# A change to a kernel

A Trainium2 kernel in raw Bass. Each change is traced through the code before it is run; then its result is given, and at the end why.

## The inputs

From the reference program:

~~~python
kernel_name = 'mk_prb_d1_jaxref_r8_114a4e'
~~~

The reference program's inputs, by name, type and shape:

~~~text
L0_attn_x: float32 [4, 512, 256]
L0_attn_wq: float32 [256, 2048]
L0_attn_w_down: float32 [256, 128]
L0_attn_w_up: float32 [128, 4096]
L0_attn_wo: float32 [2048, 256]
L0_ffn_gate_w: float32 [8, 256]
L0_ffn_w1: float32 [8, 256, 176]
L0_ffn_w2: float32 [8, 176, 256]
L0_ffn_w3: float32 [8, 256, 176]
L0_ffn_sw1: float32 [256, 176]
L0_ffn_sw2: float32 [176, 256]
L0_ffn_sw3: float32 [256, 176]
~~~

## The kernel

This version passes the check below. Parts that the changes do not touch are left out, as marked.

~~~python
from contextlib import ExitStack
import concourse.bass as bass
import numpy as np
from concourse import mybir
B, T, D = 4, 512, 256
H, DH, DL = 16, 128, 128
E, HID, TOP_K = 8, 176, 2
ROUTED_SCALE = 2.5
ROPE_BASE = 10000.0
EPS = 1e-5
SCALE = DH ** -0.5
P = 128
KD = D // P
NT = T // P
TT = B * NT
PAIRS = H // 2
HIDDEN = (E + 1) * HID
HTILES = -(-HIDDEN // P)
FPAIRS = -(-HTILES // 2)
# ... lines 20 to 25 stand in the diff
DX = D + 2
GROUPS = TT // 2
RTILES = (TOP_K * B * T + E * (P - 1)) // P
# ... lines 29 to 55 left out
def moe_attention_kernel(nc, x_d, attn_d, ffn_d, wdown_d, gate_d, cos_d, sin_d, mask_d, ident_d,
                         iota_d, sel_d, out_d):
    with ExitStack() as ctx:
        def sb(name, shape, dt=F32):
            return ctx.enter_context(nc.sbuf_tensor(name, shape, dt))
        def ps(name, shape):
            return ctx.enter_context(nc.psum_tensor(name, shape, F32))
        def sem(name):
            return ctx.enter_context(nc.semaphore(name))
# ... lines 65 to 67 left out
        acc = sb("acc", [P, TT, D])
# ... lines 69 to 76 left out
        mask = sb("mask", [P, T])
# ... lines 78 to 86 left out
        wt = sb("wt", [P, 2, FCOLS], F32R)
        wa_hi = sb("wa_hi", [P, 2, WUV], F32R)
# ... lines 89 to 96 stand in the diff
        paired_at = nc.sbuf_base
        xn = sb("xn", [P, TT, DX])
# ... lines 99 to 121 left out
        pick = sb("pick", [P, TOP_K, TT, E])
# ... lines 123 to 127 left out
        before = sb("before", [P, P], BF16)
# ... lines 129 to 135 left out
        s_bank = [ps(f"scores{i}", [P, T]) for i in range(2)]
# ... lines 137 to 140 left out
        out_bank = [ps(f"out_acc{i}", [P, 2, D]) for i in range(2)]
        ld_x0 = [sem(f"ld_first{i}") for i in range(NT)]
        ld_x, ld_const = [sem(f"ld_x{b}") for b in range(B)], sem("ld_const")
        ld_table, ld_a = sem("ld_table"), sem("ld_a")
        ld_up = sem("ld_up")
        ld_raw, st_part = sem("ld_raw"), [sem(f"st_part{n}") for n in range(3)]
        ld_xs, st_y = [sem(f"ld_xs{i}") for i in range(2)], [sem(f"st_y{i}") for i in range(2)]
        ld_w13, ld_w2 = sem("ld_w13"), sem("ld_w2")
        st_zsum = sem("st_zsum")
        st_zero, st_rows, ld_rows = sem("st_zero"), sem("st_rows"), [sem(f"ld_rows{g}") for g in range(GROUPS)]
        st_out = sem("st_out")
        stats, var_ok, std_ok = sem("stats"), sem("var_ok"), sem("std_ok")
        inv_step = sem("inv_step")
        xn_ok, xt_ok, xhi_ok, xlo_ok = sem("xn_ok"), sem("xt_ok"), sem("xhi_ok"), sem("xlo_ok")
        wd_hi_ok, wd_lo_ok = sem("wd_hi_ok"), sem("wd_lo_ok")
        ct_ok, cthi_ok, ctlo_ok = sem("ct_ok"), sem("cthi_ok"), sem("ctlo_ok")
        c_ok, clo_ok = sem("c_ok"), sem("clo_ok")
        tanh_ok = sem("tanh_ok")
        route_step, chosen_ok, rank_ok, rcopy_ok, place_ok = (sem("route_step"), sem("chosen_ok"), sem("rank_ok"),
                                                              sem("rcopy_ok"), sem("place_ok"))
        const_ok, zero_ok = sem("const_ok"), sem("zero_ok")
        ids_ok, ids2_ok, home_ok = sem("ids_ok"), sem("ids2_ok"), sem("home_ok")
        weights_ok = sem("weights_ok")
        wa_hi_ok, wa_lo_ok = sem("wa_hi_ok"), sem("wa_lo_ok")
        m_ok, m_hi_ok, m_lo_ok = sem("m_ok"), sem("m_hi_ok"), sem("m_lo_ok")
        pool_lo_ok = sem("pool_lo_ok")
        part_hi_ok, part_lo_ok = sem("part_hi_ok"), sem("part_lo_ok")
        sh_hi_ok, sh_lo_ok = sem("sh_hi_ok"), sem("sh_lo_ok")
        proj_ok, swap_ok = sem("proj_ok"), sem("swap_ok")
# ... lines 170 to 175 stand in the diff
        fx_ok, xshi_ok, xslo_ok = sem("fx_ok"), sem("xshi_ok"), sem("xslo_ok")
        hu_ok, th_ok, gated_ok, g_ok = sem("hu_ok"), sem("th_ok"), sem("gated_ok"), sem("g_ok")
        gt_ok, ghi_ok, glo_ok = sem("gt_ok"), sem("ghi_ok"), sem("glo_ok")
        y_ok, yev_ok, ysh_ok, yadd_ok = sem("y_ok"), sem("yev_ok"), sem("ysh_ok"), sem("yadd_ok")
        N_CONST, N_TABLE = 4, 3
        wd_hi = m_hi[:, 1, 0:KD * GX].rearrange("p (k n) -> p k n", k=KD)
        wd_lo = m_lo[:, 1, 0:KD * GX].rearrange("p (k n) -> p k n", k=KD)
        wd_r = probs[:, 1, 0:D].rearrange("p (k n) -> p k n", k=KD)
# ... lines 184 to 189 stand in the diff
        zeros = u_lo[:, 0:DX].bitcast(F32)
        route_t = route_m[:, 0:40 * E].rearrange("p (t e) -> p t e", e=E)
# ... lines 192 to 199 left out
        def exists(m):
            return 0 <= m < SLOTS
        def where(m):
            return (m // 8) % 2, (m % 8) // 2, m % 2
        def prep(s):
            q, r = s // 8 + 1, s % 8
            return (q, r) if s >= 0 and q < PAIRS else (None, None)
        def projections(s):
            q, r = prep(s)
            return 1 if s == 1 else q if r == 2 and q > 1 else None
        def ffn_tile(s):
            return s - F_AT if F_AT <= s <= F_LAST else None
# ... lines 212 to 232 left out
        def last_head(g, s):
            return max(m for m in range(s - 1) if where(m)[1] == g // 2)
        def groups_added(b):
            return 1 + max(ADD_ORDER.index(g) for g in (2 * b, 2 * b + 1))
        def moves_rows(s):
# ... lines 238 to 243 stand in the diff
            return 4 * (m - m % 2) + 2 * (j + 1) if paired(m) else 4 * m + j + 1
        def d_count(m, h):
            return 2 * (m - m % 2) + 2 * h + m % 2 + 1 if paired(m) else 2 * m + h + 1
        def pt_of(m, part):
            return pt_two[:, m % 2, part, :] if m >= PAIRS_FROM else (pt_hi, pt_lo)[part][:, :]
        y_bank = out_bank[1][:, :, :]
# ... lines 250 to 252 left out
        def u_parts_of(m):
            if m < SLOTS - 1:
                return ((0, T, u_bank, 4 * m + 4),)
            return (0, T // 2, u_bank, 4 * m + 2), (T // 2, T, s_bank[0], 4 * m + 4)
# ... lines 257 to 262 left out
        def _(sp):
# ... lines 264 to 281 left out
            for b in range(B):
# ... lines 283 to 285 left out
                if b == 0:
# ... lines 287 to 290 left out
                    sp.dma_start(raw_a[:, :], attn_d[0]).then_inc(ld_a, 16)
            sp.dma_start(cos_t[:, :], cos_d).then_inc(ld_table, 16)
            sp.dma_start(sin_t[:, :], sin_d).then_inc(ld_table, 16)
            sp.dma_start(mask[:, :], mask_d).then_inc(ld_table, 16)
# ... lines 295 to 301 left out
            def zero_sums():
                sp.dma_start(ys_d[1:].rearrange("(t p) d -> p t d", p=P),
                             mask[:, 0:D].unsqueeze(1).to_broadcast([P, 1 + TT, D])).then_inc(st_zsum, 16)
            def attn_weights(q):
# ... lines 306 to 308 left out
                sp.dma_start(raw_a[:, :], attn_d[q]).then_inc(ld_a, 16)
# ... lines 310 to 391 left out
            for b in (0, 2, 1):
                sp.wait_ge(add_ok, NT * (SLOTS - 8 + 2 * b + 2))
# ... lines 394 to 396 left out
            for h in range(2):
                sp.wait_ge(add_ok, NT * SLOTS - 2 + 2 * h)
# ... lines 399 to 403 left out
        def _(pe):
# ... lines 405 to 412 left out
            def value_output(bank):
                for hp in range(2):
                    last = pe.matmul(bank[:, hp * D:hp * D + D], raw_a[:, WUV + hp * DL:WUV + hp * DL + DL],
                                     raw_a[:, WO + hp * D:WO + hp * D + D], start=True, stop=True)
                last.then_inc(m_ok, 1)
# ... lines 418 to 434 left out
            def ranks():
                pe.wait_ge(chosen_ok, 1)
                pe.wait_ge(add_ok, 2)
# ... lines 438 to 443 left out
            for k in range(KD):
                x_rows(0, k, s_bank[k])
            pe.wait_ge(ld_a, 16)
            value_output(f_bank[:, :])
            def project(m, which):
                if not exists(m):
                    return
                par, b, hp = where(m)
# ... lines 452 to 472 left out
            def scores(m, i):
                if not exists(m):
                    return
                k = NT - 1 - i
                if k == 0:
                    for which in range(2):
                        pe.wait_ge(rhi_ok[which], m + 1)
# ... lines 480 to 485 stand in the diff
            def transposes(m, j):
                if not exists(m):
# ... lines 488 to 492 left out
                if late(m) and (j or late(m - 1)):
                    if not late(m - 1) and j == 1:
                        pe.wait_ge(yev_ok, RTILES)
                    pe.wait_ge(ptlo_ok, 4 * m + j - 1)
                else:
                    need(pe, ptlo_ok, 4 * m + j)
# ... lines 499 to 503 left out
            def weighted(m, j):
                if not exists(m):
# ... lines 506 to 510 left out
                pe.wait_ge(ptlo_ok, 4 * m + j + 1)
                _, b, _ = where(m)
                t, at = NT * b + j, PT_AT[j] - j * P
                for a, z, bank, done in u_parts_of(m):
                    first = max(a, j * P)
                    if first < z:
                        last = product(bank[:, first - a:z - a],
                                       [((c_hi[:, t, :], c_lo[:, t, :]), (pt_of(m, 0)[:, at + first:at + z],
# ... lines 519 to 532 stand in the diff
                        c = slice(PT_AT[j] + first - j * P, PT_AT[j] + q + T // 2 - j * P)
                        last = product(bank[:, :, first - q:T // 2],
                                       [((c_hi[:, t, :], c_lo[:, t, :]), (pt_two[:, :, 0, c], pt_two[:, :, 1, c]))],
# ... lines 536 to 541 stand in the diff
                    pe.wait_ge(ulo_ok, a + 1 + h)
                if hp == h == 0:
                    pe.wait_ge(m_lo_ok, m // 8 + 1)
                    if m % 8 == 2 and m // 8 + 1 < PAIRS:
                        pe.wait_ge(m_lo_ok, m // 8 + 2)
                pe.wait_ge(add_ok, 2 * (d_count(m, h) - 1))
                c = slice(hp * D, hp * D + D)
                hi, lo = ((u_hi[:, :], u_lo[:, :]), (ux[:, 0, :], ux[:, 1, :]))[h]
                for n in range(2):
                    t = slice((2 * hp + n) * P, (2 * hp + n + 1) * P)
# ... lines 552 to 557 stand in the diff
                par, b, hp = where(m)
                if h == 0 or m == SLOTS - 1:
# ... lines 560 to 569 left out
                need(pe, add_ok, NT * m if paired(m - 1) else NT * (m - 1) + 2 * h + 2)
                c = slice(hp * D, hp * D + D)
                for n in range(2):
                    t = slice((2 * h + n) * P, (2 * h + n + 1) * P)
                    last = product(out_bank[h][:, n, :], [((u_hi[:, t], u_lo[:, t]), (m_hi[:, par, c], m_lo[:, par, c]))],
# ... lines 575 to 581 left out
            def sorted_rows(f):
                t = routed(f)
                if t is None:
                    return
                bank_free(f)
                pe.wait_ge(ld_xs[t % 2], 16 * (t // 2 + 1))
                for k in range(KD):
                    last = pe.transpose(f_bank[:, k * P:k * P + P], xs[:, t % 2, k * P:k * P + P], ident[:, :])
                last.then_inc(fx_ok, 1)
            def hidden(f):
# ... lines 592 to 607 left out
            def hidden_rows(f):
                if f is None:
                    return
                pe.wait_ge(g_ok, f + 1)
                for c in range(2):
                    last = pe.transpose(f_bank[:, c * P:c * P + P], g[:, c * P:c * P + P], ident[:, :])
                last.then_inc(gt_ok, 1)
            def expert_output(f):
# ... lines 616 to 651 left out
            for s in range(-LEAD, SLOTS):
                if late(s):
                    scores(s + 1, 0)
                    transposes(s, 3)
                    weighted(s, 0)
                    project(s + 3, 1)
                    scores(s + 2, 3)
                    weighted(s, 1)
                    transposes(s + 1, 0)
                    weighted(s, 2)
                    weighted(s, 3)
                    transposes(s + 1, 1)
                    scores(s + 2, 2)
                    project(s + 4, 0)
                    scores(s + 2, 1)
                    transposes(s + 1, 2)
                    head_output(s, 0)
# ... lines 669 to 708 stand in the diff
                hidden_rows(f)
                if s == -LEAD:
                    pe.wait_ge(wd_lo_ok, 2)
                    latent(0, latent_bank)
                project(s + 4, 0)
                if s == -LEAD:
                    for k in range(KD):
                        x_rows(1, k, s_bank[k])
                    latent_rows(0)
# ... lines 718 to 732 stand in the diff
        def _(ac):
            def m_parts(p_count, parity, bank):
                ac.wait_ge(m_ok, p_count)
                ac.activation(m_hi[:, parity, :], bank, ACT.Copy).then_inc(m_hi_ok, 1)
# ... lines 737 to 759 left out
            for k in range(KD):
                x_high(0, k, s_bank[k])
            ac.wait_ge(ld_a, 16)
            ac.activation(wa_hi[:, 0, :], raw_a[:, 0:WUV], ACT.Copy).then_inc(wa_hi_ok, 1)
            m_parts(1, 0, f_bank[:, :])
# ... lines 765 to 784 left out
            def swap(m, which):
                if not exists(m):
                    return
                ac.wait_ge(proj_ok, 2 * m + which + 1)
                need(ac, rot_ok[which], m)
                for half in range(2):
                    last = ac.activation(swapped[64 * half:64 * half + 64, which, :],
                                         qk_bank[64 - 64 * half:128 - 64 * half, :], ACT.Copy)
                last.then_inc(swap_ok, 1)
            def rot_parts(m, which):
                if not exists(m):
                    return
                ac.wait_ge(rot_ok[which], m + 1)
                need(ac, score_ok, 4 * (m - 1))
                ac.activation(qk_hi[:, m % 2, which, :], rot[:, which, :], ACT.Copy).then_inc(rhi_ok[which], 1)
            def exps(m, i):
                if not exists(m):
                    return
                k = NT - 1 - i
                ac.wait_ge(max_ok, 4 * m + k + 1)
                if k == 0:
                    need(ac, pt_ok, 4 * (m - 1))
                    need(ac, rsum_ok, m - 3)
                n = (i + 1) * P
                ac.activation(probs[:, m % 2, PR_AT[i]:PR_AT[i] + n], s_bank[i % 2][:, 0:n], ACT.Exp,
                              bias=nbias[:, m % 2, i:i + 1], scale=-1.0,
                              accum_out=sums[:, m % 4, i:i + 1]).then_inc(exp_ok, 1)
            def pt_parts(m, j):
                if not exists(m):
                    return
                if m == PAIRS_FROM and j == 0:
                    ac.wait_ge(st_rows, 16 * TOP_K * TT)
                if m - 2 >= PAIRS_FROM:
                    ac.wait_ge(w_ok, w_count(m - 2, j))
                elif m >= PAIRS_FROM:
                    ac.wait_ge(w_ok, w_count(PAIRS_FROM - 1, NT - 1))
                elif m > 0:
# ... lines 822 to 825 left out
            def u_parts(m):
                if not exists(m):
                    return
                need(ac, d_ok, 2 * m)
# ... lines 830 to 837 stand in the diff
                    ac.wait_ge(d_ok, 2 * a)
                ac.wait_ge(w_ok, w_count(a, (1, 3)[x]))
                if x:
                    ac.activation(ux[:, 0, :], x_bank.rearrange("p a n -> p (a n)"), ACT.Copy).then_inc(uhi_ok, 1)
                else:
                    ac.activation(u_hi[:, :], y_bank.rearrange("p a n -> p (a n)"), ACT.Copy).then_inc(uhi_ok, 1)
            def sorted_parts(f):
                t = routed(f)
                if t is None:
                    return
                need(ac, hu_ok, f)
                ac.wait_ge(fx_ok, t + 1)
                ac.activation(xs_hi[:, :], f_bank[:, 0:D], ACT.Copy).then_inc(xshi_ok, 1)
            def tanh(f):
                if f is None:
                    return
                need(ac, gated_ok, f)
                ac.wait_ge(hu_ok, f + 1)
                ac.activation(th[:, :], f_bank[:, 0:HID], ACT.Tanh, scale=0.5).then_inc(th_ok, 1)
            def g_parts(f):
# ... lines 858 to 868 left out
            def result(f):
                t = routed(f)
                if t is None:
                    return
                need(ac, st_y[t % 2], 16 * (t // 2))
                ac.wait_ge(y_ok, f + 1)
                ac.wait_ge(home_ok, t + 1)
                ac.activation(ysb[:, t % 2, :], f_bank[:, 0:D], ACT.Copy,
                              scale=share[:, t % 4:t % 4 + 1]).then_inc(yev_ok, 1)
            def weights(s):
                q, r = prep(s)
                if projections(s):
                    q = projections(s)
                    need(ac, proj_ok, 16 * (q - 1))
                    ac.wait_ge(ld_a, 16 * (q + 1))
                    ac.activation(wa_hi[:, q % 2, :], raw_a[:, 0:WUV], ACT.Copy).then_inc(wa_hi_ok, 1)
                if r == 3:
                    need(ac, d_ok, 16 * (q - 1))
                    m_parts(q + 1, q % 2, out_bank[0][:, :, :].rearrange("p n d -> p (n d)"))
            for s in range(-LEAD, SLOTS):
                if late(s):
                    pt_parts(s, 2)
                    exps(s + 1, 1)
                    pt_parts(s, 3)
                    exps(s + 1, 0)
                    swap(s + 3, 1)
                    rot_parts(s + 3, 0)
                    pt_parts(s + 1, 0)
                    u_parts(s)
                    exps(s + 2, 3)
                    pt_parts(s + 1, 1)
                    rot_parts(s + 3, 1)
                    exps(s + 2, 2)
# ... lines 902 to 926 stand in the diff
                rot_parts(s + 3, 1)
                pt_parts(s + 1, 1)
# ... lines 929 to 933 left out
                swap(s + 4, 0)
                if s == -LEAD:
                    for k in range(KD):
                        x_high(1, k, s_bank[k])
# ... lines 938 to 940 left out
                elif b is not None:
# ... lines 942 to 947 left out
        def _(pool):
# ... lines 949 to 954 left out
            pool.tensor_scalar(iota_e[:, :], iota[:, :], 1.0, -float(E), ALU.mult, ALU.add).then_inc(const_ok, 1)
            for n in range(2):
                pool.tensor_scalar(steps_r[:, n, :], iota[:, :], float(P), float(n * E * P), ALU.mult,
                                   ALU.add).then_inc(const_ok, 1)
            for n in range(5):
                pool.tensor_scalar(steps_t[:, n, :], iota[:, :], 1.0, float(n * E), ALU.mult,
                                   ALU.add).then_inc(const_ok, 1)
# ... lines 962 to 984 left out
            def rotate(m, which):
                if not exists(m):
                    return
                pool.wait_ge(cosm_ok[which], m + 1)
                pool.wait_ge(sinm_ok[which], m + 1)
                pool.tensor_tensor(rot[:, which, :], rot[:, which, :], swapped[:, which, :],
                                   ALU.add).then_inc(rot_ok[which], 1)
            def rot_parts(m, which):
                if not exists(m):
                    return
                pool.wait_ge(rhi_ok[which], m + 1)
                pool.tensor_tensor(qk_lo[:, m % 2, which, :], rot[:, which, :], f32(qk_hi[:, m % 2, which, :]),
                                   ALU.subtract).then_inc(rlo_ok[which], 1)
# ... lines 998 to 1010 left out
            def result_home(f):
# ... lines 1012 to 1019 left out
                pool.indirect_dma_start(out=ys_d,
                                        out_offset=bass.IndirectOffsetOnAxis(ap=home[:, t % 4:t % 4 + 1], axis=0),
                                        in_=ysb[:, t % 2, :], in_offset=None,
                                        compute_op=ALU.add).then_inc(st_y[t % 2], 16)
# ... lines 1024 to 1032 left out
            def add_routed(group, s):
                pool.wait_ge(ld_rows[group], 16)
                pool.wait_ge(add_ok, NT * (last_head(group, s) + 1))
                a = acc[:, 2 * group:2 * group + 2, :]
                pool.tensor_tensor(a, a, results[:, 2 * group:2 * group + 2, :], ALU.add).then_inc(yadd_ok, 1)
            for s in range(-LEAD, SLOTS):
# ... lines 1039 to 1077 left out
                if s == -LEAD + 1:
                    pool.tensor_scalar(before[:, :], mask[:, T - P:T], -1.0, None, ALU.is_lt).then_inc(const_ok, 1)
        @block.vector
        def _(ve):
# ... lines 1082 to 1103 left out
            def guarded(b):
                ve.wait_ge(inv_step, b + 1)
                t = slice(NT * b, NT * b + NT)
                ve.tensor_scalar(rstd[:, 0, t], mv[:, t, 1], EPS, None, ALU.add).then_inc(var_ok, 1)
# ... lines 1108 to 1138 left out
            def m_parts(p_count, parity, bank):
                ve.wait_ge(m_hi_ok, p_count)
                ve.tensor_tensor(m_lo[:, parity, :], bank, f32(m_hi[:, parity, :]),
                                 ALU.subtract).then_inc(m_lo_ok, 1)
# ... lines 1143 to 1164 left out
            def row_ids():
# ... lines 1166 to 1169 left out
                ve.tensor_scalar(xn[:, :, D], steps_r[:, :, :].rearrange("p n e -> p (n e)"), first_id[:, 0:1],
                                 float(P), ALU.add, ALU.add).then_inc(ids_ok, 1)
# ... lines 1172 to 1183 left out
            def route_pick(k):
# ... lines 1185 to 1190 left out
                else:
                    ve.tensor_tensor(chosen[:, :].rearrange("p (t e) -> p t e", e=E), pick[:, 0, :, :],
                                     pick[:, 1, :, :], ALU.add).then_inc(chosen_ok, 1)
# ... lines 1194 to 1212 left out
            def place_starts():
                for to, of, d in ((1, 0, 1), (2, 1, 2), (1, 2, 4)):
                    step(ve.tensor_tensor(tiles_of[:, to, E:2 * E], tiles_of[:, of, E:2 * E],
                                          tiles_of[:, of, E - d:2 * E - d], ALU.add))
                step(ve.tensor_tensor(tiles_of[:, 2, E:2 * E], ends, tiles_of[:, 0, E:2 * E], ALU.subtract))
                step(ve.scalar_tensor_tensor(out=work[:, :, :],
                                             in0=tiles_of[:, 2, E:2 * E].unsqueeze(1).to_broadcast(all_t),
                                             scalar=float(P), in1=rank, op0=ALU.mult, op1=ALU.add))
            def place_rows():
                for k in range(TOP_K):
                    last = ve.tensor_tensor(pick[:, k, :, :], pick[:, k, :, :], work[:, :, :], ALU.mult)
                step(last)
                for k in range(TOP_K):
                    last = ve.tensor_reduce(tsum[:, k, :], pick[:, k, :, :], AX.X, ALU.add)
                step(last)
                ve.tensor_copy(place[:, :, :], tsum[:, :, :]).then_inc(place_ok, 1)
            def place_owners():
# ... lines 1230 to 1232 left out
                step(ve.tensor_reduce(owner_f, route_t, AX.X, ALU.add))
                ve.tensor_scalar(owner[:, :], owner_f, float(E - 1), None, ALU.min).then_inc(place_ok, 1)
            def cos_product(m, which):
                if not exists(m):
                    return
                ve.wait_ge(swap_ok, 2 * m + which + 1)
                need(ve, rlo_ok[which], m)
                ve.tensor_tensor(rot[:, which, :], qk_bank[:, :], cos_t[:, :], ALU.mult).then_inc(cosm_ok[which], 1)
            def rotate(m, which):
                if not exists(m):
                    return
                ve.wait_ge(cosm_ok[which], m + 1)
                ve.wait_ge(sinm_ok[which], m + 1)
                ve.tensor_tensor(rot[:, which, :], rot[:, which, :], swapped[:, which, :],
                                 ALU.add).then_inc(rot_ok[which], 1)
            def row_max(m, i):
                if not exists(m):
                    return
# ... lines 1251 to 1257 stand in the diff
                    return
                ve.wait_ge(exp_ok, 4 * m + NT)
                ve.reciprocal(rsum[:, m % 4, :], sums[:, m % 4, :]).then_inc(rsum_ok, 1)
            def pt_parts(m, j):
                if not exists(m):
                    return
                ve.wait_ge(pthi_ok, 4 * m + j + 1)
                n = T - j * P
                c = slice(PT_AT[j], PT_AT[j] + n)
                ve.tensor_tensor(pt_of(m, 1)[:, c], turn_bank(m, j)[:, 0:n], f32(pt_of(m, 0)[:, c]),
                                 ALU.subtract).then_inc(ptlo_ok, 1)
            def u_parts(m):
                if not exists(m):
                    return
                if m == 0:
                    ve.wait_ge(st_zero, 16 * 3)
# ... lines 1274 to 1287 stand in the diff
                b = where(m)[1]
                ve.wait_ge(d_ok, d_count(m, h))
                ve.wait_ge(rsum_ok, m + 1)
                need(ve, add_ok, steps["adds"] - (0 if paired(m) else 2))
# ... lines 1292 to 1294 left out
                for n in range(2):
                    i = 2 * h + n
                    a = acc[:, NT * b + i, :]
                    bank = out_bank[0 if paired(m) else h]
                    ve.scalar_tensor_tensor(out=a, in0=bank[:, n, :], scalar=rsum[:, m % 4, i:i + 1], in1=a,
                                            op0=ALU.mult, op1=ALU.add).then_inc(add_ok, 1)
# ... lines 1301 to 1308 left out
            def sorted_parts(f):
                t = routed(f)
                if t is None:
                    return
                ve.wait_ge(xshi_ok, t + 1)
                ve.tensor_tensor(xs_lo[:, :], f_bank[:, 0:D], f32(xs_hi[:, :]), ALU.subtract).then_inc(xslo_ok, 1)
            def gate_h(f):
                if f is None:
                    return
                ve.wait_ge(th_ok, f + 1)
                need(ve, g_ok, f)
                ve.scalar_tensor_tensor(out=gated[:, :], in0=th[:, :], scalar=1.0, in1=f_bank[:, 0:HID],
                                        op0=ALU.add, op1=ALU.mult).then_inc(gated_ok, 1)
            def gate_up(f):
                if f is None:
                    return
                ve.wait_ge(gated_ok, f + 1)
                need(ve, gt_ok, f)
                last = ve.tensor_tensor(g[:, 0:HID], gated[:, :], f_bank[:, HID:UP], ALU.mult)
                if routed(f) is not None:
                    last = ve.tensor_tensor(g[:, P + HALF:P + HALF + REST], gated[:, P:HID],
                                            f_bank[:, HID + P:UP], ALU.mult)
                last.then_inc(g_ok, 1)
            def g_parts(f):
                if f is None:
                    return
                ve.wait_ge(ghi_ok, f + 1)
                ve.tensor_tensor(g_lo[:, :], f_bank[:, 0:2 * P], f32(g_hi[:, :]), ALU.subtract).then_inc(glo_ok, 1)
            def add_shared(f):
# ... lines 1338 to 1340 left out
                need(ve, add_ok, steps["adds"])
                a = acc[:, f, :]
                ve.scalar_tensor_tensor(out=a, in0=f_bank[:, 0:D], scalar=0.5, in1=a, op0=ALU.mult,
                                        op1=ALU.add).then_inc(ysh_ok, 1)
# ... lines 1345 to 1352 stand in the diff
                    row_max(s + 2, 3)
                    cos_product(s + 3, 1)
                    pt_parts(s + 1, 0)
                    u_parts(s)
                    row_max(s + 2, 2)
                    invert_sums(s + 1)
                    pt_parts(s + 1, 1)
                    row_max(s + 2, 1)
                    add_head(s, 0)
# ... lines 1362 to 1375 stand in the diff
                if s == PICK_AT:
                    route_scores()
# ... lines 1378 to 1385 left out
                if s == PLACE_AT + 1:
                    place_starts()
# ... lines 1388 to 1404 stand in the diff
                if sums_keys(s):
                    rotate(s + 3, 1)
# ... lines 1407 to 1430 stand in the diff
                cos_product(s + 4, 0)
                if s == -LEAD:
                    for k in range(KD):
                        x_low(1, k, s_bank[k])
# ... lines 1435 to 1443 left out
def _pairs_of_heads(wq, w_up, wo):
    halves = np.concatenate([np.arange(0, DH, 2), np.arange(1, DH, 2)])
    blob = np.zeros((PAIRS, P, ATTN_COLS), wq.dtype)
    q = wq.reshape(KD, P, PAIRS, 2, DH)[..., halves]
    blob[:, :, WQ:WK] = q.transpose(2, 1, 0, 3, 4).reshape(PAIRS, P, -1)
    kv = w_up.reshape(DL, PAIRS, 2, 2, DH)
    blob[:, :, WK:WUV] = kv[:, :, :, 0, :][..., halves].transpose(1, 0, 2, 3).reshape(PAIRS, P, -1)
# ... lines 1451 to 1465 left out
def _constants():
# ... lines 1467 to 1470 left out
    mask = np.zeros((P, T), np.float32)
# ... lines 1472 to 1501 left out
~~~

## The check

Each version is built for the chip and then run in the instruction-level simulator with its race detector on. The run must end, and the outputs must be finite and agree with the reference within bounds. A version can fail by a data race, a semaphore race, a deadlock, NaN or inf, wrong values, a read of memory that it has not written, or a refusal by the build. The simulator fills memory that was never written with NaN and refuses most reads of bytes that still belong to an earlier tile.

## Change 1, to the kernel above

~~~diff
--- before.py
+++ after.py
@@ -20,6 +20,7 @@
 SLOTS = H * B
 LEAD = 4
 CPARTS = 3
+HALVES_FROM = 20
 PAIRS_FROM, PAIRS_TO = 16, 54
 GX = DL + E
 BIG = 1e30
@@ -89,8 +90,8 @@
         wa_lo = sb("wa_lo", [P, 2, WUV], F32R)
         m_hi = sb("m_hi", [P, 2, 2 * D], F32R)
         m_lo = sb("m_lo", [P, 2, 2 * D], F32R)
-        qk_hi = sb("qk_hi", [P, 2, 2, T], F32R)
-        qk_lo = sb("qk_lo", [P, 2, 2, T], F32R)
+        qk = sb("qk", [P, 2, 2, 2, T], F32R)
+        qk_hi, qk_lo = qk[:, 0, :, :, :], qk[:, 1, :, :, :]
         swapped = sb("swapped", [P, 2, T])
         rot = sb("rot", [P, 2, T])
         probs = sb("probs", [P, 2, PROBS])
@@ -170,6 +171,7 @@
         cosm_ok, sinm_ok, rot_ok, rhi_ok, rlo_ok = ([sem(f"{n}_{x}") for x in "qk"] for n in (
             "cosm_ok", "sinm_ok", "rot_ok", "rhi_ok", "rlo_ok"))
         score_ok, max_ok, exp_ok, rsum_ok = sem("score_ok"), sem("max_ok"), sem("exp_ok"), sem("rsum_ok")
+        low_ok = sem("low_ok")
         pt_ok, pthi_ok, ptlo_ok = sem("pt_ok"), sem("pthi_ok"), sem("ptlo_ok")
         w_ok, uhi_ok, ulo_ok = sem("w_ok"), sem("uhi_ok"), sem("ulo_ok")
         d_ok, add_ok = sem("d_ok"), sem("add_ok")
@@ -184,6 +186,7 @@
         route_m = ysb[:, :, :].rearrange("p a d -> p (a d)")
         score, work = (route_m[:, n * TT * E:(n + 1) * TT * E].rearrange("p (t e) -> p t e", t=TT) for n in (2, 3))
         ranks_of = route_m[:, 0:TT * E + E]
+        low = pick[:, 0, :, :].rearrange("p t e -> p (t e)")
         latent_bank = rank_bank = out_bank[0][:, :, :].rearrange("p n d -> p (n d)")
         rows_bank = out_bank[1][:, :, :].rearrange("p n d -> p (n d)")
         three = u_bank[:, 0:3 * GX].rearrange("p (i n) -> p i n", i=3)
@@ -238,6 +241,8 @@
             return s in SCATTERS
         def sums_keys(s):
             return moves_rows(s) or s in (-3,)
+        def halves(m):
+            return exists(m) and m >= HALVES_FROM
         def paired(m):
             return PAIRS_FROM <= m < PAIRS_TO
         def w_count(m, j):
@@ -480,6 +485,12 @@
                         pe.wait_ge(rlo_ok[which], m + 1)
                 need(pe, exp_ok, 4 * m + k - 1)
                 n, q = (i + 1) * P, slice(i * P, i * P + P)
+                if i == 0 and halves(m):
+                    pe.matmul(s_bank[0][:, 0:2 * P].rearrange("p (a n) -> p a n", a=2), qk_hi[:, m % 2, 0, q],
+                              qk[:, :, m % 2, 1, 0:P], start=True, stop=False)
+                    pe.matmul(s_bank[0][:, 0:P], qk_lo[:, m % 2, 0, q], qk_hi[:, m % 2, 1, 0:P], start=False,
+                              stop=True).then_inc(score_ok, 1)
+                    return
                 product(s_bank[i % 2][:, 0:n],
                         [((qk_hi[:, m % 2, 0, q], qk_lo[:, m % 2, 0, q]),
                           (qk_hi[:, m % 2, 1, 0:n], qk_lo[:, m % 2, 1, 0:n]))], True, True).then_inc(score_ok, 1)
@@ -519,14 +530,16 @@
                                                                           pt_of(m, 1)[:, at + first:at + z]))],
                                        j == 0, 4 * m + j + 1 == done)
                 last.then_inc(w_ok, 1)
-            def weighted_pair(s, j):
-                a = s - 1
+            def weighted_pair(m, j):
+                if not paired(m):
+                    return
+                a = m - 1
                 if j == 0:
                     pe.wait_ge(ulo_ok, a)
                     if a == PAIRS_FROM:
                         pe.wait_ge(add_ok, NT * a)
-                pe.wait_ge(ptlo_ok, 4 * s + j + 1)
-                t = NT * where(s)[1] + j
+                pe.wait_ge(ptlo_ok, 4 * m + j + 1)
+                t = NT * where(m)[1] + j
                 for q, bank in ((0, y_bank), (T // 2, x_bank)):
                     first = max(q, j * P)
                     if first < q + T // 2:
@@ -536,6 +549,8 @@
                                        j == 0, j == q // P + 1)
                 last.then_inc(w_ok, 2)
             def pair_output(m, h):
+                if not paired(m):
+                    return
                 par, b, hp = where(m)
                 a = m - hp
                 if hp == 0:
@@ -552,6 +567,12 @@
                     last = product(out_bank[0][:, n, :], [((hi[:, t], lo[:, t]), (m_hi[:, par, c], m_lo[:, par, c]))],
                                    n == 0, n == 1, skip_group_check=True)
                 last.then_inc(d_ok, 1)
+            def next_values(s):
+                q, r = prep(s)
+                if r == 3:
+                    pe.wait_ge(ld_a, 16 * (q + 1))
+                    pe.wait_ge(add_ok, NT * (s - 1) + (0 if paired(s) else 2))
+                    value_output(out_bank[0][:, :, :].rearrange("p n d -> p (n d)"))
             def head_output(m, h):
                 if not exists(m):
                     return
@@ -669,40 +690,85 @@
                     head_output(s, 1)
                     continue
                 f = ffn_tile(s)
-                q, r = prep(s)
+                if paired(s) and s % 2:
+                    scores(s + 1, 0)
+                    weighted_pair(s, 0)
+                    sorted_rows(f)
+                    project(s + 3, 1)
+                    transposes(s, 3)
+                    scores(s + 2, 3)
+                    weighted_pair(s, 1)
+                    hidden(f)
+                    scores(s + 2, 2)
+                    transposes(s + 1, 0)
+                    weighted_pair(s, 2)
+                    weighted_pair(s, 3)
+                    next_values(s)
+                    scores(s + 2, 1)
+                    hidden_rows(f)
+                    project(s + 4, 0)
+                    transposes(s + 1, 1)
+                    expert_output(f)
+                    transposes(s + 1, 2)
+                    continue
+                if paired(s):
+                    scores(s + 1, 0)
+                    pair_output(s - 2, 0)
+                    sorted_rows(f)
+                    project(s + 3, 1)
+                    transposes(s, 3)
+                    scores(s + 2, 3)
+                    pair_output(s - 1, 0)
+                    hidden(f)
+                    scores(s + 2, 2)
+                    transposes(s + 1, 0)
+                    pair_output(s - 2, 1)
+                    next_values(s)
+                    scores(s + 2, 1)
+                    hidden_rows(f)
+                    project(s + 4, 0)
+                    transposes(s + 1, 1)
+                    pair_output(s - 1, 1)
+                    expert_output(f)
+                    transposes(s + 1, 2)
+                    continue
+                if s == PAIRS_TO:
+                    scores(s + 1, 0)
+                    pair_output(s - 2, 0)
+                    project(s + 3, 1)
+                    transposes(s, 3)
+                    scores(s + 2, 3)
+                    pair_output(s - 1, 0)
+                    weighted(s, 0)
+                    weighted(s, 1)
+                    scores(s + 2, 2)
+                    transposes(s + 1, 0)
+                    pair_output(s - 2, 1)
+                    weighted(s, 2)
+                    weighted(s, 3)
+                    scores(s + 2, 1)
+                    project(s + 4, 0)
+                    transposes(s + 1, 1)
+                    pair_output(s - 1, 1)
+                    head_output(s, 0)
+                    head_output(s, 1)
+                    transposes(s + 1, 2)
+                    continue
                 scores(s + 1, 0)
-                if s % 2 and paired(s):
-                    weighted_pair(s, 0)
-                elif paired(s - 1):
-                    weighted_pair(s - 1, 2)
-                    weighted_pair(s - 1, 3)
-                    pair_output(s - 1, 0)
-                elif not paired(s):
-                    weighted(s, 0)
+                weighted(s, 0)
                 sorted_rows(f)
                 project(s + 3, 1)
                 transposes(s, 3)
                 scores(s + 2, 3)
-                if s % 2 and paired(s):
-                    weighted_pair(s, 1)
-                if s == PAIRS_TO:
-                    weighted(s, 0)
-                if not paired(s):
-                    weighted(s, 1)
+                weighted(s, 1)
                 hidden(f)
                 scores(s + 2, 2)
                 transposes(s + 1, 0)
-                if s % 2 == 0 and paired(s - 1):
-                    pair_output(s - 2, 1)
-                if not paired(s):
-                    weighted(s, 2)
-                    weighted(s, 3)
+                weighted(s, 2)
+                weighted(s, 3)
                 if s > -LEAD:
                     batch_latents(s - 1)
-                if r == 3:
-                    pe.wait_ge(ld_a, 16 * (q + 1))
-                    pe.wait_ge(add_ok, NT * (s - 1) + (0 if paired(s) else 2))
-                    value_output(out_bank[0][:, :, :].rearrange("p n d -> p (n d)"))
+                next_values(s)
                 if s == PICK_AT + 1:
                     ranks()
                 scores(s + 2, 1)
@@ -718,15 +784,8 @@
                 else:
                     batch_rows(s)
                 transposes(s + 1, 1)
-                if s == PAIRS_TO:
-                    pair_output(s - 1, 1)
-                if not paired(s):
-                    head_output(s, 0)
-                    head_output(s, 1)
-                elif s % 2:
-                    pair_output(s - 1, 0)
-                elif paired(s - 1):
-                    pair_output(s - 1, 1)
+                head_output(s, 0)
+                head_output(s, 1)
                 expert_output(f)
                 transposes(s + 1, 2)
         @block.scalar
@@ -830,8 +889,10 @@
                 for a, z, bank, done in u_parts_of(m):
                     ac.wait_ge(w_ok, done)
                     ac.activation(u_hi[:, a:z], bank[:, 0:z - a], ACT.Copy).then_inc(uhi_ok, 1)
-            def pair_parts(s, x):
-                a = s - 1
+            def pair_parts(m, x):
+                if not paired(m):
+                    return
+                a = m - 1
                 if paired(a - 2):
                     ac.wait_ge(d_ok, d_count(a - 1, x))
                 else:
@@ -902,25 +963,77 @@
                     swap(s + 4, 0)
                     continue
                 f, b, b1 = ffn_tile(s), pro_batch(s), pro_batch(s - 1)
+                if paired(s) and s % 2:
+                    result(ffn_tile(s - 1))
+                    pt_parts(s, 2)
+                    exps(s + 1, 1)
+                    sorted_parts(f)
+                    exps(s + 1, 0)
+                    pt_parts(s, 3)
+                    swap(s + 3, 1)
+                    exps(s + 2, 3)
+                    tanh(f)
+                    pair_parts(s, 0)
+                    rot_parts(s + 3, 0)
+                    pt_parts(s + 1, 0)
+                    pair_parts(s, 1)
+                    weights(s)
+                    exps(s + 2, 2)
+                    g_parts(f)
+                    rot_parts(s + 3, 1)
+                    pt_parts(s + 1, 1)
+                    swap(s + 4, 0)
+                    continue
+                if paired(s):
+                    result(ffn_tile(s - 1))
+                    pt_parts(s, 2)
+                    exps(s + 1, 1)
+                    sorted_parts(f)
+                    exps(s + 1, 0)
+                    pt_parts(s, 3)
+                    swap(s + 3, 1)
+                    exps(s + 2, 3)
+                    tanh(f)
+                    rot_parts(s + 3, 0)
+                    pt_parts(s + 1, 0)
+                    weights(s)
+                    exps(s + 2, 2)
+                    g_parts(f)
+                    rot_parts(s + 3, 1)
+                    pt_parts(s + 1, 1)
+                    swap(s + 4, 0)
+                    continue
+                if s == PAIRS_TO:
+                    result(ffn_tile(s - 1))
+                    pt_parts(s, 2)
+                    exps(s + 1, 1)
+                    exps(s + 1, 0)
+                    pt_parts(s, 3)
+                    swap(s + 3, 1)
+                    exps(s + 2, 3)
+                    rot_parts(s + 3, 0)
+                    pt_parts(s + 1, 0)
+                    u_parts(s)
+                    weights(s)
+                    exps(s + 2, 2)
+                    rot_parts(s + 3, 1)
+                    pt_parts(s + 1, 1)
+                    swap(s + 4, 0)
+                    continue
                 result(ffn_tile(s - 1))
                 pt_parts(s, 2)
                 exps(s + 1, 1)
                 sorted_parts(f)
                 exps(s + 1, 0)
-                if s % 2 == 0 and paired(s - 1):
-                    pair_parts(s - 1, 1)
                 pt_parts(s, 3)
                 swap(s + 3, 1)
                 exps(s + 2, 3)
                 tanh(f)
-                if s % 2 and paired(s):
-                    pair_parts(s, 0)
                 rot_parts(s + 3, 0)
                 pt_parts(s + 1, 0)
                 if s > -LEAD:
                     batch_latents(b1)
-                if not paired(s):
-                    u_parts(s)
+                u_parts(s)
                 weights(s)
                 exps(s + 2, 2)
                 g_parts(f)
@@ -1251,7 +1364,11 @@
                 ve.wait_ge(score_ok, 4 * m + NT - i)
                 n = (i + 1) * P
                 a = s_bank[i % 2][:, 0:n]
-                ve.tensor_tensor_reduce(a, a, mask[:, T - n:T], -SCALE, 3e38, ALU.add, ALU.min,
+                to_add = mask[:, T - n:T]
+                if i == 0 and halves(m):
+                    ve.wait_ge(low_ok, m - HALVES_FROM + 1)
+                    to_add = low[:, :]
+                ve.tensor_tensor_reduce(a, a, to_add, -SCALE, 3e38, ALU.add, ALU.min,
                                         nbias[:, m % 2, i:i + 1]).then_inc(max_ok, 1)
             def invert_sums(m):
                 if not exists(m):
@@ -1274,14 +1391,26 @@
                 for n, (a, z, bank, _) in enumerate(u_parts_of(m)):
                     ve.wait_ge(uhi_ok, m + 1 + n)
                     ve.tensor_tensor(u_lo[:, a:z], bank[:, 0:z - a], f32(u_hi[:, a:z]), ALU.subtract).then_inc(ulo_ok, 1)
-            def pair_parts(s, x):
-                ve.wait_ge(uhi_ok, s + x)
+            def pair_parts(m, x):
+                if not paired(m):
+                    return
+                ve.wait_ge(uhi_ok, m + x)
                 if x:
                     ve.tensor_tensor(ux[:, 1, :], x_bank.rearrange("p a n -> p (a n)"), f32(ux[:, 0, :]),
                                      ALU.subtract).then_inc(ulo_ok, 1)
                 else:
                     ve.tensor_tensor(u_lo[:, :], y_bank.rearrange("p a n -> p (a n)"), f32(u_hi[:, :]),
                                      ALU.subtract).then_inc(ulo_ok, 1)
+            def next_values(s):
+                q, r = prep(s)
+                if r == 3:
+                    m_parts(q + 1, q % 2, out_bank[0][:, :, :].rearrange("p n d -> p (n d)"))
+            def add_low(m):
+                if not halves(m):
+                    return
+                ve.wait_ge(score_ok, 4 * m + NT)
+                ve.wait_ge(max_ok, 4 * m)
+                ve.tensor_tensor(low[:, :], s_bank[0][:, P:2 * P], mask[:, T - P:T], ALU.add).then_inc(low_ok, 1)
             def add_head(m, h):
                 if not exists(m):
                     return
@@ -1345,8 +1474,9 @@
                 steps["shared"] += 1
             for s in range(-LEAD, SLOTS + 1):
                 if late(s):
+                    add_low(s + 1)
+                    pt_parts(s, 2)
                     row_max(s + 1, 0)
-                    pt_parts(s, 2)
                     pt_parts(s, 3)
                     add_head(s - 1, 1)
                     rotate(s + 3, 0)
@@ -1362,14 +1492,78 @@
                     cos_product(s + 4, 0)
                     continue
                 f, b, b1 = ffn_tile(s), pro_batch(s), pro_batch(s - 1)
+                if paired(s) and s % 2:
+                    add_low(s + 1)
+                    pt_parts(s, 2)
+                    row_max(s + 1, 0)
+                    add_head(s - 2, 1)
+                    sorted_parts(f)
+                    pt_parts(s, 3)
+                    row_max(s + 2, 3)
+                    rotate(s + 3, 0)
+                    cos_product(s + 3, 1)
+                    gate_h(f)
+                    gate_up(f)
+                    pair_parts(s, 0)
+                    row_max(s + 2, 2)
+                    pt_parts(s + 1, 0)
+                    pair_parts(s, 1)
+                    next_values(s)
+                    invert_sums(s + 1)
+                    row_max(s + 2, 1)
+                    g_parts(f)
+                    pt_parts(s + 1, 1)
+                    cos_product(s + 4, 0)
+                    continue
+                if paired(s):
+                    add_low(s + 1)
+                    pt_parts(s, 2)
+                    row_max(s + 1, 0)
+                    add_head(s - 2, 0)
+                    sorted_parts(f)
+                    pt_parts(s, 3)
+                    row_max(s + 2, 3)
+                    rotate(s + 3, 0)
+                    cos_product(s + 3, 1)
+                    add_head(s - 1, 0)
+                    gate_h(f)
+                    gate_up(f)
+                    row_max(s + 2, 2)
+                    pt_parts(s + 1, 0)
+                    add_head(s - 2, 1)
+                    next_values(s)
+                    invert_sums(s + 1)
+                    row_max(s + 2, 1)
+                    g_parts(f)
+                    pt_parts(s + 1, 1)
+                    cos_product(s + 4, 0)
+                    continue
+                if s == PAIRS_TO:
+                    add_low(s + 1)
+                    pt_parts(s, 2)
+                    row_max(s + 1, 0)
+                    add_head(s - 2, 0)
+                    pt_parts(s, 3)
+                    row_max(s + 2, 3)
+                    rotate(s + 3, 0)
+                    cos_product(s + 3, 1)
+                    add_head(s - 1, 0)
+                    row_max(s + 2, 2)
+                    pt_parts(s + 1, 0)
+                    add_head(s - 2, 1)
+                    u_parts(s)
+                    invert_sums(s + 1)
+                    row_max(s + 2, 1)
+                    pt_parts(s + 1, 1)
+                    add_head(s - 1, 1)
+                    add_head(s, 0)
+                    cos_product(s + 4, 0)
+                    continue
                 q, r = prep(s)
                 row_max(s + 1, 0)
                 pt_parts(s, 2)
                 add_shared(ffn_tile(s - 1))
-                if not paired(s - 1):
-                    add_head(s - 1, 1)
-                elif s % 2 and paired(s - 2):
-                    add_head(s - 2, 1)
+                add_head(s - 1, 1)
                 for n in part_steps(s - 1):
                     expert_parts(n)
                 sorted_parts(f)
@@ -1388,17 +1582,12 @@
                     place_rows()
                 if s == PLACE_AT + 2:
                     place_owners()
-                if s % 2 == 0 and paired(s - 1):
-                    pair_parts(s - 1, 1)
-                    add_head(s - 1, 0)
                 pt_parts(s, 3)
                 row_max(s + 2, 3)
                 rotate(s + 3, 0)
                 cos_product(s + 3, 1)
                 gate_h(f)
                 gate_up(f)
-                if s % 2 and paired(s):
-                    pair_parts(s, 0)
                 if s == 1 - LEAD:
                     normalised(2)
                 row_max(s + 2, 2)
@@ -1407,24 +1596,15 @@
                 pt_parts(s + 1, 0)
                 if s > -LEAD:
                     batch_latents(b1)
-                if s % 2 == 0 and paired(s - 1):
-                    add_head(s - 2, 1)
-                if not paired(s):
-                    u_parts(s)
-                if r == 3:
-                    m_parts(q + 1, q % 2, out_bank[0][:, :, :].rearrange("p n d -> p (n d)"))
+                u_parts(s)
+                next_values(s)
                 if s == PICK_AT + 1:
                     copy_ranks()
                 invert_sums(s + 1)
                 row_max(s + 2, 1)
                 g_parts(f)
                 pt_parts(s + 1, 1)
-                if s == PAIRS_TO:
-                    add_head(s - 1, 1)
-                if not paired(s):
-                    add_head(s, 0)
-                elif s % 2:
-                    add_head(s - 1, 0)
+                add_head(s, 0)
                 if s == -LEAD:
                     latent_low(0, latent_bank)
                     ve.wait_ge(ld_table, 16 * N_TABLE)
~~~

### Trace

1. Hunks in order.
- `HALVES_FROM = 20`.
- `qk_hi`, `qk_lo` become views of one `qk`.
- New semaphore `low_ok`.
- `low` is a view of `pick[:, 0]`.
- `halves(m)` is added.
- PE `scores` with i = 0 writes `s_bank[0][:, 0:256]` with two matmuls.
- PE `weighted_pair` and `pair_output` gain a `paired(m)` guard, and `next_values` is added.
- The PE loop gets separate bodies for odd paired, even paired and `PAIRS_TO` steps.
- ACT `pair_parts` is guarded, and the ACT loop is split the same way.
- DVE `row_max` reads `low` and waits on `low_ok`. `pair_parts` is guarded; `next_values` and `add_low` are added.
- The DVE late body and the three new DVE bodies change the order of `add_low`, `row_max`, `pt_parts` and `add_head` (`add_ok`, `out_bank`, `acc`).

2. `qk` space. Before: two tensors of 2*2*512*4 = 8192 bytes. After: one of 16384 bytes in the same place. `paired_at = nc.sbuf_base` follows at the same address, so nothing moves.

3. Is the halved score legal and right? The output is `[P, 2, 128]` fp32, 1 KiB inside one bank. The moving operand `qk[:, :, m % 2, 1, 0:P]` steps 2048 elements from hi to lo inside one tensor row. The first matmul starts the bank and gives qhi·khi in columns 0:128 and qhi·klo in 128:256. The second adds qlo·khi to 0:128, whose bits are set. The matmul with `stop` covers only a subset, as in `weighted`, whose j = 3 product covers 384:512 of a group begun over 0:512. The three terms are complete once `low` is added.

4. Are the `low` accesses ordered? For m = 20, `add_low(20)` runs at s = 19. It waits `score_ok` 84 and `max_ok` 80, the latter being the last `row_max` of head 19. `row_max(20, 0)` waits `low_ok` 1. For m = 21, `add_low` waits `max_ok` 84, posted by the previous reader of `low`. Head 63 is handled at s = 62 with `low_ok` 44 = 63 - 20 + 1. `s_bank[0]` is rewritten by `scores(m + 1, 2)` after `exp_ok` 4m + 4, which follows `row_max(m, 0)` and so `add_low`. The shape is 16*8 = 128 columns. The other users of `pick` after step 19, and whether anything overlays it, are in lines left out. The visible `place_rows` feeds scatters that `st_rows` gates before head 16's parts.

5. Pair order in a middle trip, s = 18 and 19. PE at 18: `pair_output` (16,0), (17,0), (16,1), (17,1), with `d_count` 33, 34, 35, 36. DVE at 18: `add_head` (16,0), (17,0), (16,1); at 19: `add_head(17, 1)`. Each half occurs once. At 19 `next_values` waits `add_ok` 4*18 = 72, heads 0 to 17, posted by that last add. The counts agree if `add_ok` stood at 64 before head 16.

6. `weighted_pair(19, 0..3)` posts `w_ok` 74, 76, 78, 80. ACT `pair_parts(19, 0)` wants `w_count(18, 1)` = 76 and x = 1 wants 80. `pt_parts(20, 0)` wants `w_count(18, 0)` = 74, issued earlier on PE. No cycle appears.

7. First trip, s = 16. It is even and `paired(16)` is true, so the new even body runs. On PE, `pair_output(14, 0)` returns by the new guard `if not paired(m)`. Does DVE have the same guard? The body runs `add_head(s - 2, 0)`, `add_head(s - 1, 0)`, `add_head(s - 2, 1)`, that is (14,0), (15,0), (14,1). `add_head` opens only with `if not exists(m): return`, then `b = where(m)[1]`. Heads 14 and 15 exist, so all three execute.

8. What had been added already? Step 14 did (14,0). The generic body at s = 15 does `add_head(s - 1, 1)` = (14,1) and `add_head(s, 0)` = (15,0). So all three calls at s = 16 are repeats. The old code called `add_head(15, 1)` at s = 16 through `if not paired(s - 1)`; that call now comes at s = 17 as `add_head(s - 2, 1)`.

9. Counting `add_ok`, two per call: after s = 15 it is 4*15 + 2 = 62. At s = 16 the repeats take it to 64, 66, 68. At s = 17 the real (15,1) takes it to 70. The repeats wait `d_ok` 29, 31, 30, all already posted or due from PE step 15, so none blocks. Lines 1292 to 1294 inside `add_head` are left out; the old passing body reached the adds through them for every existing head.

10. Who relies on 64? `weighted_pair(17, 0)` has `if a == PAIRS_FROM: pe.wait_ge(add_ok, NT * a)`, which is 64. It then writes `y_bank = out_bank[1][:, :, :]`. That wait is meant to show that head 15's half 1 has left `out_bank[1]`. Now 64 is met by the repeated (14,0), before (15,1) has been read.

11. Do other waits order them? At s = 17 PE runs `scores(18, 0)`, then `weighted_pair(17, 0)`, waiting `ulo_ok` 16 (from `u_parts(15)`), `add_ok` 64 and `ptlo_ok` 69 (from `pt_parts(17, 0)` at DVE step 16). All precede DVE step 17. PE's `transposes(17, 2)` waits `ptlo_ok` 70, posted at the end of DVE step 16, which orders the repeated (14,1) read but not (15,1). DVE at step 17 runs `pt_parts(17, 2)`, `row_max(18, 0)`, then `add_head(15, 1)`. `row_max(18, 0)` waits for `scores(18, 0)`, directly behind which PE issues `weighted_pair(17, 0)`. Nothing makes PE wait for `add_head(15, 1)`.

12. So PE writes `out_bank[1]` while DVE's read of the same bank and partitions is unordered. The Trainium skill's PSUM page says a TensorE write and a VectorE read on one bank and quadrant must be kept apart by a semaphore, or they collide.

13. Values: the repeats also add head 15's `out_bank[0]` scaled by head 14's `rsum`, so `acc` would be wrong even on a lucky schedule. Later `add_ok` waits on PE are 6 too low against the new count, loosening the `out_bank[0]` protection in `pair_output` as well.

14. At s = 54, (52,0), (53,0), (52,1), (53,1), (54,0) are each called once; that border is sound. The `ffn` calls dropped there depend on `F_LAST`, which is left out.

15. Ranking: the unordered pair on `out_bank[1]` at step 17 exists on every schedule and is met before any output is compared. Wrong sums come second. The forecast is a data race.

Verdict before the run: it fails with a data race (chance of passing: 4 in 100).

### Result

The version failed with a data race.

~~~text
RaceCondition: Single-core race (core 0)
READ(acc) without proper synchronization with prior op WRITE(acc) which is DVE instruction #582, but this READ is only synchronized with DVE instructions through #581.
Prior Instruction I-13293 : DVE TensorScalarPtr wait:S[ysh_ok]>=16 out=[dt.float32@acc_set+3072:[[4096, 128], [1, 256]]] in=[dt.float32@out_acc0_set:[[512, 128], [1, 256]], dt.float32@rsum_set+12:[[16, 128], [1, 1]], dt.float32@acc_set+3072:[[4096, 128], [1, 256]]] op0=AluOpType.mult reverse0=False op1=AluOpType.add reverse1=False apply_transpose=False is_tensor_scalar_addr=False is_scalar_tensor_tensor=True is_tensor_tensor_scan=False negate_second_output=False  update:S[add_ok]++1
Current Instruction I-13306 : DVE TensorScalarPtr wait:S[ysh_ok]>=16 out=[dt.float32@acc_set+3072:[[4096, 128], [1, 256]]] in=[dt.float32@out_acc0_set:[[512, 128], [1, 256]], dt.float32@rsum_set+8:[[16, 128], [1, 1]], dt.float32@acc_set+3072:[[4096, 128], [1, 256]]] op0=AluOpType.mult reverse0=False op1=AluOpType.add reverse1=False apply_transpose=False is_tensor_scalar_addr=False is_scalar_tensor_tensor=True is_tensor_tensor_scan=False negate_second_output=False  update:S[add_ok]++1
  F
~~~

## Trying a fix

Steps 7 to 9 found it. The current write of `acc` tile 12 scales by `rsum` 8, head 14; the prior one by `rsum` 12, head 15. That is `add_head(14, 0)` repeated at step 16 behind `add_head(15, 0)`, whose last posts it does not await. The three calls need a `paired(s - 2)` guard.

~~~diff
--- before.py
+++ after.py
@@ -1520,5 +1520,6 @@
                     pt_parts(s, 2)
                     row_max(s + 1, 0)
-                    add_head(s - 2, 0)
+                    if paired(s - 2):
+                        add_head(s - 2, 0)
                     sorted_parts(f)
                     pt_parts(s, 3)
@@ -1526,10 +1527,12 @@
                     rotate(s + 3, 0)
                     cos_product(s + 3, 1)
-                    add_head(s - 1, 0)
+                    if paired(s - 2):
+                        add_head(s - 1, 0)
                     gate_h(f)
                     gate_up(f)
                     row_max(s + 2, 2)
                     pt_parts(s + 1, 0)
-                    add_head(s - 2, 1)
+                    if paired(s - 2):
+                        add_head(s - 2, 1)
                     next_values(s)
                     invert_sums(s + 1)
~~~

At step 16 nothing is added; `add_head(15, 1)` at step 17 brings `add_ok` from 62 to 64, so `weighted_pair(17, 0)` waits for the real last read of `out_bank[1]`. No cycle results: that add needs only `d_ok` 32 and `scores(18, 0)`, issued ahead of the wait. The risk lies in what the first fault hid: the halved score from head 20 on, other users of `pick`, and calls dropped at the borders. A pass is likelier than not. Chance of passing: 80 in 100.

The patched version passed the check.

The run confirms that the guards end the repeats and that `add_head(15, 1)` may come at step 17; the patched version was not run on a chip. The patch cures the fault and keeps the change's order, giving up nothing of it. Another place for `add_head(15, 1)` is step 16, which made that call before the change.

"needs only `d_ok` 32 and `scores(18, 0)`" is false: `add_head` also waits for `rsum_ok` 16, and `pt_parts(17, 2)` ahead of it for `pthi_ok` 71.

## Why change 1 failed

The deciding rule comes from the message and the Trainium skill's VectorE page: DVE's DRAIN does not make a same-engine read after write safe. Before the change, consecutive calls for unpaired heads touched different rows, so `steps["adds"] - 2` could leave out the latest two adds; paired heads subtract 0. The lines that raise `steps["adds"]` are left out; that the repeated call's wait does not cover `add_head(15, 0)` is shown by the message. A chip would be harmed on any schedule, since the repeats add extra terms to `acc`.

The trace in hindsight. Steps 7 and 8 decided it, and they hold. The reported pair was missed, though. Step 9 weighed only `d_ok` ("so none blocks") and did not test the `steps["adds"] - 2` wait against two successive calls on row 12.

Step 15 is false only in its ranking, which puts "the unordered pair on `out_bank[1]` at step 17" first: the DVE pair on `acc` at s = 16 is earlier.

The `out_bank[1]` race of steps 10 to 12 follows from the code, but no run showed it. The wrong sums of step 13 are certain from the code, not run. The patched version has neither. In the simulator its pass bears out steps 3 and 6 and settles what steps 4, 5 and 14 left open. Step 4 leaned on left-out uses of `pick`, step 14 on `F_LAST`.

To carry over. When a guarded schedule is split into straight bodies, run the first step of each body and check that every engine skips the same heads. Where a wait leaves out the latest increments, check that consecutive calls still touch different rows.
